# A change to a kernel

A Trainium2 kernel in Tile for eight cores. Each change is traced through the code before it is run; then its result is given, and at the end why.

## The inputs

From the reference program:

~~~python
kernel_name = 'mk_adaln_d1_jaxref_r4_0bc225'
~~~

The reference program's inputs, by name, type and shape, before any split over the cores:

~~~text
L0_attn_x: bfloat16 [8, 2048, 256]
L0_attn_w_qkv: bfloat16 [256, 1536]
L0_attn_b_qkv: bfloat16 [1536]
L0_attn_w_fc: bfloat16 [512, 256]
L0_attn_b_fc: bfloat16 [256]
L0_attn_gamma: bfloat16 [256]
L0_attn_beta: bfloat16 [256]
L0_ffn_W_r: bfloat16 [256, 256]
L0_ffn_W_k: bfloat16 [256, 256]
L0_ffn_W_v: bfloat16 [256, 256]
L0_ffn_mu_r: bfloat16 [256]
L0_ffn_mu_k: bfloat16 [256]
L0_c: bfloat16 [8, 256]
L0_wmod: bfloat16 [256, 1536]
~~~

## The kernel

This version passes the check below.

~~~python
import concourse.bass as bass
from concourse import mybir
from concourse.libnrt import PhysicalAddress, get_dma_mask_from_physical, logical_to_physical_core_id
BF = mybir.dt.bfloat16
F32 = mybir.dt.float32
A = mybir.ActivationFunctionType
O = mybir.AluOpType
AX = mybir.AxisListType
ET = mybir.EngineType
ALL = ("core_a", "core_b", "hbm")
NP = 8
NARM = 512
DL = 0.25
def input_shard_spec():
    return {"L0_attn_x": (ALL, None, None), "L0_c": (ALL, None)}
def kernel(tc, ins, outs):
    nc = tc.nc
    V, S, G, PE = nc.vector, nc.scalar, nc.gpsimd, nc.tensor
    out = outs[0]
    x = ins["L0_attn_x"]
    xv = x[0].rearrange("(b j p) d -> b p j d", p=128, j=2)
    xq = x[0].rearrange("(q j p) d -> q p j d", p=128, j=4)
    ov = out.rearrange("b (u j p) d -> u p b j d", p=128, j=2)
    with tc.sbuf_pool(name="cst", bufs=1) as cst, tc.sbuf_pool(name="wk", bufs=3) as wk, \
            tc.sbuf_pool(name="wk6", bufs=6) as wk6, \
            tc.psum_pool(name="ps", bufs=1) as ps:
        def C(shape, dt, name):
            return cst.tile(shape, dt, name=name)
        def P(shape, dt, name, tag, bufs):
            return ps.tile(shape, dt, name=name, tag=tag, bufs=bufs)
        X = [C([128, 4, 256], BF, f"X{q}") for q in range(4)]
        XH = [C([128, 2, 258], BF, f"XH{b}") for b in range(8)]
        XB = [C([128, 2, 256], BF, f"XB{b}") for b in range(8)]
        XT = [C([128, 2, 512], BF, f"XT{q}") for q in range(4)]
        H = [C([128, 2, 2 + 256], BF, f"H{u}") for u in range(NP)]
        every = [C([128, 7, 2, 256], BF, f"ev{u}") for u in range(NP)]
        mine = [C([128, 2, 256], BF, f"mine{u}") for u in range(NP)]
        row = lambda n: ins[n].rearrange("(o n) -> o n", o=1)
        nc.sync.dma_start(out=X[0][:, 0:2], in_=xv[0])
        nc.sync.dma_start(out=X[0][:, 2:4], in_=xv[1])
        for q in range(1, 4):
            nc.sync.dma_start(out=X[q][:], in_=xq[q])
        crow = C([1, 256], BF, "crow")
        S.dma_start(out=crow[:], in_=ins["L0_c"][:, :])
        brow = C([1, 1536], BF, "brow")
        S.dma_start(out=brow[:], in_=row("L0_attn_b_qkv"))
        bfc = C([1, 256], BF, "bfc")
        S.dma_start(out=bfc[:], in_=row("L0_attn_b_fc"))
        wm = ins["L0_wmod"].rearrange("(k p) n -> p k n", p=128)
        wmA = C([128, 2, 512], BF, "wmA")
        nc.sync.dma_start(out=wmA[:], in_=wm[:, :, 0:512])
        wmB = C([128, 2, 1024], BF, "wmB")
        nc.sync.dma_start(out=wmB[:], in_=wm[:, :, 512:1536])
        wqkv = C([128, 2, 1536], BF, "wqkv")
        nc.sync.dma_start(out=wqkv[:], in_=ins["L0_attn_w_qkv"].rearrange("(k p) n -> p k n", p=128))
        wfc = C([128, 4, 256], BF, "wfc")
        nc.sync.dma_start(out=wfc[:], in_=ins["L0_attn_w_fc"].rearrange("(k p) n -> p k n", p=128))
        gbb = C([128, 2, 256], BF, "gbb")
        for i, n in enumerate(("L0_attn_gamma", "L0_attn_beta")):
            nc.sync.dma_start(out=gbb[:, i, :], in_=row(n).broadcast_to([128, 256]))
        mu_rows = C([1, 2, 256], BF, "mu_rows")
        nc.sync.dma_start(out=mu_rows[:, 0, :], in_=row("L0_ffn_mu_r"))
        nc.sync.dma_start(out=mu_rows[:, 1, :], in_=row("L0_ffn_mu_k"))
        wf = []
        for n in ("W_r", "W_k", "W_v"):
            t = C([128, 2, 256], BF, n)
            nc.sync.dma_start(out=t[:], in_=ins[f"L0_ffn_{n}"].rearrange("(k p) n -> p k n", p=128))
            wf.append(t)
        man = tc.manual_schedule(engines={ET.PE, ET.Activation, ET.DVE, ET.Pool})
        man.__enter__()
        ones = C([128, 512], BF, "ones")
        V.memset(ones[:], 1.0)
        hcol = C([128, 4], BF, "hcol")
        V.memset(hcol[:, 0:1], 0.5)
        V.memset(hcol[:, 1:2], -1.0 / 256)
        V.memset(hcol[:, 2:3], 1.0 / (256 * DL))
        mhalf = C([128, 2], F32, "mhalf")
        V.memset(mhalf[:], -0.5)
        for b in range(8):
            V.memset(XH[b][:, :, 256:258], 1.0)
        V.memset(H[0][:, :, 0:2], 0.0)
        ident = C([128, 128], BF, "ident")
        G.memset(ident[:], 0.0)
        G.affine_select(out=ident[:], in_=ident[:], pattern=[[-1, 128]], compare_op=O.not_equal,
                        fill=1.0, base=0, channel_multiplier=1)
        bqb, bkb = C([33, 512], BF, "bqb"), C([33, 512], BF, "bkb")
        G.memset(bqb[:], 0.0)
        G.memset(bkb[:], 0.0)
        ab = C([128, 4, 128], BF, "ab")
        V.memset(ab[:], 0.0)
        jrow = C([128, 2], F32, "jrow")
        S.activation(jrow[:], mhalf[:], A.Tanh)
        def fill(n, tag="pt"):
            w = P([128, 512], F32, "fill", tag, 2)
            for _ in range(n):
                PE.matmul(w[:], ones[:, 0:128], ones[:], start=True, stop=True)
        gp = [P([128, 512], F32, f"g{k}", "pa", 2) for k in range(2)]
        sts = [C([128, 2, 6], F32, f"st{b}") for b in range(8)]
        mvs = [C([128, 2, 2], F32, f"mv{b}") for b in range(8)]
        ves = [C([128, 2], F32, f"ve{b}") for b in range(8)]
        nms = [C([128, 2], F32, f"nm{b}") for b in range(8)]
        rss = [C([128, 2], F32, f"rs{b}") for b in range(8)]
        nbs = [C([128, 2], F32, f"nb{b}") for b in range(8)]
        def xt(t):
            return X[t // 4][:, t % 4, :]
        def bn(t):
            V.bn_stats(sts[t // 2][:, t % 2, :], xt(t))
        def ag(b):
            for j in range(2):
                V.bn_aggr(mvs[b][:, j, :], sts[b][:, j, :])
        def vn(b):
            V.tensor_scalar(ves[b][:], mvs[b][:, :, 1], 1e-5, None, O.add)
            V.tensor_scalar(nms[b][:], mvs[b][:, :, 0], -1.0, None, O.mult)
            G.tensor_tensor(rss[b][:], ves[b][:], mhalf[:], O.pow)
            if b != 6:
                G.tensor_tensor(nbs[b][:], nms[b][:], rss[b][:], O.mult)
        def apply_act(t):
            b, j = t // 2, t % 2
            S.activation(XH[b][:, j, 0:256], xt(t), A.Identity, bias=nbs[b][:, j:j + 1], scale=rss[b][:, j:j + 1])
        def apply_dve(t):
            b, j = t // 2, t % 2
            V.tensor_scalar(XH[b][:, j, 0:256], xt(t), mvs[b][:, j, 0:1], rss[b][:, j:j + 1], O.subtract, O.mult)
        def gram(t):
            b, j = t // 2, t % 2
            for k in range(2):
                PE.matmul(gp[k][:, k * 128:257], XH[b][:, j, k * 128:(k + 1) * 128], XH[b][:, j, k * 128:257], start=t == 0, stop=t == 15)
        def xtr(q, tag="pt"):
            r = []
            for k in range(2):
                tp = P([128, 512], BF, "tpx", tag, 2)
                for j in range(4):
                    PE.transpose(tp[:, j * 128:(j + 1) * 128], XH[2 * q + j // 2][:, j % 2, k * 128:(k + 1) * 128], ident[:])
                r.append(tp)
            return r
        def xev(q, r, eng):
            for k in range(2):
                if eng[k] == "a":
                    S.activation(XT[q][:, k, :], r[k][:], A.Copy, bias=DL)
                else:
                    V.tensor_scalar(XT[q][:, k, :], r[k][:], DL, None, O.add)
        fill(9)
        ccol = P([128, 2], F32, "ccol", "pv", 1)
        for k in range(2):
            PE.matmul(ccol[:, k:k + 1], crow[:, k * 128:(k + 1) * 128], hcol[0:1, 0:1], start=True, stop=True)
        fill(1)
        th = C([128, 2], F32, "thc")
        sl = C([128, 2], F32, "sl")
        shl = C([128, 2, 4], BF, "shl")
        mc = C([128, 4], F32, "mc")
        ca1 = C([128, 2], F32, "ca1")
        sahl = C([128, 2, 4], BF, "sahl")
        uc = C([128, 2], F32, "uc")
        E = C([128, 2, 256], BF, "E")
        krow = C([1, 256], BF, "krow")
        V.memset(krow[:], 1.0 / (256 * DL))
        S.activation(th[:], ccol[:], A.Tanh)
        bn(0)
        bn(1)
        ag(0)
        bn(2)
        vn(0)
        bn(3)
        ag(1)
        apply_act(0)
        apply_act(1)
        bn(4)
        vn(1)
        bn(5)
        V.scalar_tensor_tensor(sl[:], th[:], 1.0, ccol[:], O.add, O.mult)
        ag(2)
        V.tensor_copy(shl[:, :, 0], sl[:])
        bn(6)
        V.tensor_tensor(shl[:, :, 1], sl[:], shl[:, :, 0], O.subtract)
        V.tensor_scalar(shl[:, :, 2], shl[:, :, 0], -DL, None, O.mult)
        vn(2)
        bn(7)
        ag(3)
        for t in range(2, 6):
            apply_act(t)
        bqf, bkf = C([1, 512], F32, "bqf"), C([1, 512], F32, "bkf")
        bps = [P([128, 512], F32, nm, "pk", 2) for nm in ("bq", "bk")]
        gz = P([128, 2, 256], F32, "gz", "pr", 1)
        gram(0)
        fill(1)
        gram(1)
        fill(1)
        gram(2)
        fill(1)
        PE.matmul(bps[0][:], ones[0:1, 0:128], brow[:, 0:512], start=True, stop=False)
        gram(3)
        PE.matmul(bps[1][:], ones[0:1, 0:128], brow[:, 512:1024], start=True, stop=False)
        mcp = P([128, 4, 2], F32, "mcp", "pv", 1)
        for a in range(4):
            for k in range(2):
                PE.matmul(mcp[:, a, :], wmA[:, k, a * 128:(a + 1) * 128], shl[:, k, 0:2], start=k == 0, stop=k == 1)
        bn(8)
        vn(3)
        bn(9)
        ag(4)
        V.tensor_reduce(mc[:], mcp[:], AX.X, O.add)
        bn(10)
        vn(4)
        V.tensor_scalar(ca1[:], mc[:, 2:4], 1.0, None, O.add)
        V.tensor_copy(sahl[:, :, 0], mc[:, 0:2])
        bn(11)
        ag(5)
        V.tensor_tensor(sahl[:, :, 1], mc[:, 0:2], sahl[:, :, 0], O.subtract)
        V.scalar_tensor_tensor(uc[:], ca1[:], -DL, mc[:, 0:2], O.mult, O.add)
        V.tensor_scalar(uc[:], uc[:], 1.0 / (256 * DL), None, O.mult)
        V.tensor_scalar(E[:, 0, :], ones[:, 0:256], uc[:, 0:1], None, O.mult)
        bn(12)
        vn(5)
        bn(13)
        ag(6)
        wkp, wqd = C([128, 2, 512], BF, "wkp"), C([128, 2, 512], BF, "wqd")
        def wscale(dst, off, k):
            V.tensor_scalar(dst[:, k, :], wqkv[:, k, off:off + 512], ca1[:, k:k + 1], None, O.mult)
        V.tensor_scalar(E[:, 1, :], ones[:, 0:256], uc[:, 1:2], None, O.mult)
        bn(14)
        vn(6)
        bn(15)
        ag(7)
        vn(7)
        gabs, gsg = C([128, 2, 256], F32, "gabs"), C([128, 2, 256], F32, "gsg")
        g2 = C([128, 2, 256], F32, "g2")
        wfm = C([128, 4], F32, "wfm")
        jk4 = C([128, 256], BF, "jk4")
        wfcc = C([128, 4, 256], BF, "wfcc")
        def wmean(p):
            V.tensor_scalar(jk4[:], wfc[:, p, :], 1.0 / 256, 0.0, O.mult, O.add, accum_out=wfm[:, p:p + 1])
        def gate(i):
            V.scalar_tensor_tensor(g2[:, i, :], gabs[:, i, :], 0.5, gsg[:, i, :], O.max, O.mult)
        wscale(wkp, 512, 0)
        apply_dve(12)
        apply_dve(13)
        wscale(wkp, 512, 1)
        apply_dve(15)
        work = []
        for i, o in ((0, 0), (1, 768)):
            for n in range(4):
                k, h = n // 2, n % 2
                work.append(lambda i=i, o=o, n=n, k=k, h=h: PE.matmul(gz[:, i, :], shl[:, k, h:h + 1].broadcast_to([128, 128]),
                                                                     wmB[:, k, o:o + 256], start=n == 0, stop=n == 3))
        for w, off in ((0, 0), (1, 512)):
            for k in range(2):
                for h in range(2):
                    work.append(lambda w=w, off=off, k=k, h=h: PE.matmul(bps[w][:], sahl[:, k, h:h + 1].broadcast_to([128, 128]),
                                                                        wqkv[:, k, off:off + 512], start=False, stop=k == 1 and h == 1))
        for t in range(4, 8):
            if t > 5:
                apply_act(t)
            gram(t)
            for _ in range(2):
                work.pop(0)()
        for t in range(8, 12):
            apply_act(t)
        S.activation(gabs[:], gz[:], A.Abs, scale=2.0)
        apply_act(14)
        V.tensor_scalar(gsg[:], gz[:], 0.0, 0.5, O.is_ge, O.subtract)
        gate(0)
        for t in range(8, 16):
            gram(t)
            work.pop(0)()
        S.activation(bqb[32:33, :], bps[0][32:33, :], A.Copy)
        fill(1)
        gs = C([128, 2, 258], BF, "gs")
        V.tensor_copy(gs[:, 0, 0:257], gp[0][:, 0:257])
        S.activation(gs[:, 1, 128:257], gp[1][:, 128:257], A.Copy)
        S.activation(bkb[0:1, :], bps[1][0:1, :], A.Copy)
        S.activation(bqf[:], bps[0][0:1, :], A.Copy)
        tb = P([128, 128], BF, "tb", "pt", 2)
        PE.transpose(tb[:], gs[:, 0, 128:256], ident[:])
        wmean(0)
        V.tensor_copy(gs[:, 1, 0:128], tb[:])
        wscale(wqd, 0, 0)
        wscale(wqd, 0, 1)
        wmean(1)
        tsb = C([128, 2, 512], BF, "tsb")
        tz = {}
        for m in (1, 0):
            t = tz[m] = P([128, 512], F32, "tz", "pt", 2)
            for k in range(2):
                PE.matmul(t[:], gs[:, k, m * 128:(m + 1) * 128], wkp[:, k, :], start=k == 0, stop=k == 1)
        rws = []
        for w in (wqd, wkp):
            rw = P([128, 512], F32, "rw", "pa", 2)
            for k in range(2):
                PE.matmul(rw[:], gs[:, k, 256:257].broadcast_to([128, 128]), w[:, k, :], start=k == 0, stop=k == 1)
            rws.append(rw)
        S.activation(tsb[:, 1, :], tz[1][:], A.Copy)
        V.tensor_copy(tsb[:, 0, :], tz[0][:])
        S.activation(bkf[:], bps[1][0:1, :], A.Copy, scale=2048.0)
        V.tensor_copy(bqb[0:1, :], rws[0][0:1, :])
        S.activation(bkb[32:33, :], rws[1][32:33, :], A.Copy)
        for k in range(2):
            V.scalar_tensor_tensor(E[:, k, k * 128:(k + 1) * 128], ident[:], ca1[:, k:k + 1],
                                   E[:, k, k * 128:(k + 1) * 128], O.mult, O.add)
        wmean(2)
        wmean(3)
        gg, gbeta = C([128, 256], BF, "gg"), C([128, 256], BF, "gbeta")
        G.tensor_tensor(gbeta[:], gbb[:, 1, :], g2[:, 0, :], O.mult)
        G.tensor_tensor(gg[:], gbb[:, 0, :], g2[:, 0, :], O.mult)
        def xb(b):
            for j in range(2):
                G.tensor_tensor(XB[b][:, j, :], xt(2 * b + j), gbeta[:], O.add)
        xb(0)
        xb(1)
        for p in range(4):
            G.tensor_scalar(wfcc[:, p, :], wfc[:, p, :], wfm[:, p:p + 1], None, O.subtract)
        xb(2)
        xb(3)
        rr = P([128, 512], F32, "rr", "pr", 1)
        for _ in range(2):
            PE.matmul(rr[:], ones[:, 0:128], ones[:], start=True, stop=True)
        scp = P([128, 4, 64], F32, "scp", "pv", 1)
        hs = [(p, h, slice(p * 128 + h * 64, p * 128 + h * 64 + 64), scp[h * 64:h * 64 + 64, p, :]) for p in range(4) for h in range(2)]
        for p, h, c, o in hs:
            for k in range(2):
                PE.matmul(o, wqd[:, k, c], tsb[:, k, c], start=p == 0 and k == 0, stop=False)
        for p, h, c, o in hs:
            PE.matmul(o, bqb[:, c], bkb[:, c], start=False, stop=False)
        for p, h, c, o in hs:
            PE.matmul(o, bqf[:, c], bkf[:, c], start=False, stop=p == 3)
        tv = []
        for h2 in range(2):
            t = P([128, 2, 256], F32, "tv", "pt", 2)
            for i in range(2):
                c = slice(1024 + (2 * h2 + i) * 128, 1024 + (2 * h2 + i + 1) * 128)
                for k in range(2):
                    PE.matmul(t[:, i, :], wqkv[:, k, c], E[:, k, :], start=k == 0, stop=False)
                PE.matmul(t[:, i, :], brow[:, c], krow[:], start=False, stop=True)
            tv.append(t)
        PE.matmul(rr[:, 0:256], ones[0:1, 0:128], bfc[:], start=True, stop=False)
        for k in range(2):
            PE.matmul(rr[:, 0:256], shl[:, k, 0:1].broadcast_to([128, 128]), wmA[:, k, 0:256], start=False, stop=False)
            PE.matmul(rr[:, 0:256], shl[:, k, 2:3].broadcast_to([128, 128]), wmA[:, k, 256:512], start=False, stop=k == 1)
        r0 = xtr(0, "pk")
        fill(1, "pa")
        mq = C([128, 4], F32, "mq")
        cb1 = C([128, 2], F32, "cb1")
        mu, mu1 = C([128, 4], F32, "mu"), C([128, 4], F32, "mu1")
        wrc, wrp = C([128, 2, 256], BF, "wrc"), C([128, 2, 256], BF, "wrp")
        wkc, wkpv = C([128, 2, 256], BF, "wkc"), C([128, 2, 256], BF, "wkpv")
        wvf = C([128, 2, 256], BF, "wvf")
        def ffn_t(a, tag, bufs):
            t = P([128, 2, 256], BF, "tpf", tag, bufs)
            for k in range(2):
                for m in range(2):
                    PE.transpose(t[:, k, m * 128:(m + 1) * 128], wf[a][:, m, k * 128:(k + 1) * 128], ident[:])
            return t
        mx, ex = C([128, 4], F32, "mx"), C([128, 4, 64], F32, "ex")
        sm, rec = C([128, 4], F32, "sm"), C([128, 4], F32, "rec")
        V.tensor_reduce(mx[:], scp[:], AX.X, O.max)
        V.tensor_tensor(ex[:], scp[:], mx[:].unsqueeze(2).broadcast_to([128, 4, 64]), O.subtract)
        S.activation(ex[:], ex[:], A.Exp, scale=0.125)
        wvt = C([128, 4, 256], BF, "wvt")
        for h2 in range(2):
            S.activation(wvt[:, 2 * h2:2 * h2 + 2, :], tv[h2][:], A.Copy)
        V.tensor_reduce(sm[:], ex[:], AX.X, O.add)
        V.reciprocal(rec[:], sm[:])
        for h in range(2):
            r = slice(h * 64, h * 64 + 64)
            V.tensor_tensor(ab[r, :, r], ex[r], rec[r].unsqueeze(2).broadcast_to([64, 4, 64]), O.mult)
        rsum, rneg = C([128, 1], F32, "rsum"), C([128, 2], F32, "rneg")
        rrs = C([128, 256], F32, "rrs")
        S.activation(rrs[:], rr[:, 0:256], A.Copy, scale=1.0 / (256 * DL), accum_out=rsum[:])
        xev(0, r0, "aa")
        dic = C([128, 2, 256], F32, "dic")
        vts = C([128, 4, 256], BF, "vts")
        vps = []
        for h2 in range(2):
            vp = P([128, 2, 256], F32, "vp", "pa", 2)
            for i in range(2):
                PE.matmul(vp[:, i, :], ab[:, 2 * h2 + i, :], wvt[:, 2 * h2 + i, :], start=True, stop=True)
            vps.append(vp)
        V.tensor_scalar(rneg[:], ca1[:], rsum[:], -1.0 / 256, O.add, O.mult)
        V.tensor_scalar(dic[:, 0, :], rrs[:], rneg[:, 0:1], None, O.add)
        V.tensor_copy(vts[:, 0:2, :], vps[0][:])
        S.activation(vts[:, 2:4, :], vps[1][:], A.Copy)
        V.tensor_scalar(dic[:, 1, :], rrs[:], rneg[:, 1:2], None, O.add)
        for k in range(2):
            V.scalar_tensor_tensor(dic[:, k, k * 128:(k + 1) * 128], ident[:], ca1[:, k:k + 1],
                                   dic[:, k, k * 128:(k + 1) * 128], O.mult, O.add)
        msb = C([128, 2, 256], BF, "msb")
        mps = []
        for k in range(2):
            mp = P([128, 256], F32, "mp", "pk", 2)
            for p in range(4):
                PE.matmul(mp[:], vts[:, p, k * 128:(k + 1) * 128], wfcc[:, p, :], start=p == 0, stop=p == 3)
            mps.append(mp)
        for k in range(2):
            V.tensor_tensor(msb[:, k, :], mps[k][:], dic[:, k, :], O.add)
        sb_c = mq[:, 0:2]
        def ffn_pe():
            mcq = P([128, 16], F32, "mcq", "pv", 1)
            for a in range(4):
                for k in range(2):
                    PE.matmul(mcq[:, 2 * a:2 * a + 2], wmB[:, k, 256 + a * 128:256 + (a + 1) * 128], shl[:, k, 0:2], start=k == 0, stop=k == 1)
            for a in range(2):
                for k in range(2):
                    c = 8 + 2 * a + k
                    PE.matmul(mcq[:, c:c + 1], mu_rows[:, a, k * 128:(k + 1) * 128], ones[0:1, 0:1], start=True, stop=True)
            return mcq, ffn_t(1, "pk", 2), ffn_t(0, "pk", 2), ffn_t(2, "pr", 1)
        def ffn_small(mcq):
            V.tensor_reduce(mq[:], mcq[:, 0:8].rearrange("p (a b) -> p a b", b=2), AX.X, O.add)
            V.tensor_copy(mu[:], mcq[:, 8:12])
            V.tensor_scalar(mu1[:], mcq[:, 8:12], -1.0, 1.0, O.mult, O.add)
            V.tensor_scalar(cb1[:], mq[:, 2:4], 1.0, None, O.add)
        def ffn_w(a, t, wc, wp):
            for k in range(2):
                S.activation(wc[:, k, :], t[:, k, :], A.Copy, scale=mu[:, 2 * a + k:2 * a + k + 1])
            for k in range(2):
                V.tensor_scalar(wp[:, k, :], t[:, k, :], mu1[:, 2 * a + k:2 * a + k + 1], None, O.mult)
        def ffn_v(t):
            gate(1)
            for k in range(2):
                V.scalar_tensor_tensor(wvf[:, k, :], t[:, k, :], 0.5, g2[:, 1, :], O.mult, O.mult)
        x1s, pks, prs, kas, ths, pys, r1s, mv2s, r2s, sss, v1s, sts2 = ({} for _ in range(12))
        v2s, nm2s, nb2s, n2s, pts, krs, pvs, pds = ({} for _ in range(8))
        def stA_pe(u):
            q, j0 = u // 2, 2 * (u % 2)
            py = pys[u] = P([128, 2, 256], F32, "py", "pa", 2)
            for i in range(2):
                for k in range(2):
                    PE.matmul(py[:, i, :], XT[q][:, k, (j0 + i) * 128:(j0 + i + 1) * 128], msb[:, k, :], start=k == 0, stop=k == 1)
        def stA_sq(u):
            ss = sss[u] = wk.tile([128, 2], F32, name="ss")
            jk = wk.tile([128, 256], BF, name="jk")
            for i in range(2):
                S.activation(jk[:], pys[u][:, i, :], A.Square, scale=1.0 / 16, accum_out=ss[:, i:i + 1])
        def stA_eps(u):
            v1 = v1s[u] = wk.tile([128, 2], F32, name="v1")
            V.tensor_scalar(v1[:], sss.pop(u)[:], 1e-6, None, O.add)
        def stA_pow(u):
            r1 = r1s[u] = wk.tile([128, 2], F32, name="r1")
            G.tensor_tensor(r1[:], v1s.pop(u)[:], mhalf[:], O.pow)
        def stB_1(u):
            py, r1 = pys.pop(u), r1s.pop(u)
            t1 = wk.tile([128, 2, 256], BF, name="t1")
            x1 = x1s[u] = wk6.tile([128, 2, 256], BF, name="x1")
            st = sts2[u] = wk.tile([128, 2, 6], F32, name="st2")
            for i in range(2):
                V.scalar_tensor_tensor(t1[:, i, :], py[:, i, :], r1[:, i:i + 1], gg[:], O.mult, O.mult)
            for i in range(2):
                V.tensor_tensor(x1[:, i, :], t1[:, i, :], XB[u][:, i, :], O.add)
        def stB_2(u):
            for i in range(2):
                V.bn_stats(sts2[u][:, i, :], x1s[u][:, i, :])
        def stB_ag(u, i):
            if i == 0:
                mv2s[u] = wk.tile([128, 2, 2], F32, name="mv2")
            V.bn_aggr(mv2s[u][:, i, :], sts2[u][:, i, :])
        def stB_v(u):
            mv = mv2s[u]
            v2 = v2s[u] = wk.tile([128, 2], F32, name="v2")
            nm = nm2s[u] = wk.tile([128, 1], F32, name="nm2")
            V.tensor_scalar(v2[:], mv[:, :, 1], 1e-5, None, O.add)
            V.tensor_scalar(nm[:], mv[:, 1, 0:1], -1.0, None, O.mult)
        def stB_pow(u):
            r2 = r2s[u] = wk.tile([128, 2], F32, name="r2")
            nb = nb2s[u] = wk.tile([128, 1], F32, name="nb2")
            G.tensor_tensor(r2[:], v2s.pop(u)[:], mhalf[:], O.pow)
            G.tensor_tensor(nb[:], nm2s.pop(u)[:], r2[:, 1:2], O.mult)
        def stC_n2(u):
            n2 = n2s[u] = wk.tile([128, 2, 256], BF, name="n2")
            mv, r2, nb, x1 = mv2s.pop(u), r2s.pop(u), nb2s.pop(u), x1s[u]
            return (lambda: V.tensor_scalar(n2[:, 0, :], x1[:, 0, :], mv[:, 0, 0:1], r2[:, 0:1], O.subtract, O.mult),
                    lambda: S.activation(n2[:, 1, :], x1[:, 1, :], A.Identity, bias=nb[:], scale=r2[:, 1:2]))
        def stC_tr(u):
            n2 = n2s.pop(u)
            pt = pts[u] = P([128, 2, 256], BF, "pth", "pt", 2)
            for i in range(2):
                for k in range(2):
                    PE.transpose(pt[:, k, i * 128:(i + 1) * 128], n2[:, i, k * 128:(k + 1) * 128], ident[:])
        def stC_h(u):
            pt = pts.pop(u)
            if u >= NP - 2:
                V.tensor_scalar(H[u][:, 1, 2:258], pt[:, 1, :], cb1[:, 1:2], sb_c[:, 1:2], O.mult, O.add)
            for k in range(1 if u >= NP - 2 else 2):
                S.activation(H[u][:, k, 2:258], pt[:, k, :], A.Identity, bias=sb_c[:, k:k + 1], scale=cb1[:, k:k + 1])
        def stC_carry(u):
            if u + 1 < NP:
                G.tensor_copy(H[u + 1][:, :, 1:2], H[u][:, :, 257:258])
        def stD_k(u):
            pk = pks[u] = P([128, 2, 256], F32, "pk", "pk", 2)
            for d in range(2):
                n = 0
                for k in range(2):
                    for w, sh in ((wkc, 0), (wkpv, 1)):
                        PE.matmul(pk[:, d, :], w[:, k, d * 128:(d + 1) * 128], H[u][:, k, 2 - sh:258 - sh], start=n == 0, stop=n == 3)
                        n += 1
        def stD_relu(u):
            kr = krs[u] = wk.tile([128, 2, 256], BF, name="kr")
            S.activation(kr[:], pks.pop(u)[:], A.Relu)
        def stD_sq(u):
            kr = krs.pop(u)
            ka = kas[u] = wk.tile([128, 2, 256], BF, name="ka")
            (V if u >= NP - 2 else G).tensor_tensor(ka[:], kr[:], kr[:], O.mult)
        def stD_r(u):
            pr = prs[u] = P([128, 2, 256], F32, "pr", "pr", 1)
            for i in range(2):
                n = 0
                for k in range(2):
                    for w, sh in ((wrc, 0), (wrp, 1)):
                        a = 2 + i * 128 - sh
                        PE.matmul(pr[:, i, :], H[u][:, k, a:a + 128], w[:, k, :], start=n == 0, stop=n == 3)
                        n += 1
        def stD_tanh(u):
            th = ths[u] = wk.tile([128, 2, 256], BF, name="th")
            S.activation(th[:], prs.pop(u)[:], A.Tanh, scale=0.5)
        def stE_pe(u):
            ka = kas.pop(u)
            pv = pvs[u] = P([128, 2, 256], F32, "pv", "pv", 1)
            for i in range(2):
                for k in range(2):
                    PE.matmul(pv[:, i, :], ka[:, k, i * 128:(i + 1) * 128], wvf[:, k, :], start=k == 0, stop=k == 1)
        def stE_pd(u):
            pd = pds[u] = wk.tile([128, 2, 256], BF, name="pd")
            V.scalar_tensor_tensor(pd[:], ths.pop(u)[:], 1.0, pvs.pop(u)[:], O.add, O.mult)
        def stE_out(u):
            V.tensor_tensor(mine[u][:], pds.pop(u)[:], x1s.pop(u)[:], O.add)
        with tc.collective(replica_groups=[list(range(8))], shared_outs=[t[:] for t in every], sems=NP,
                           alternate_barrier_sems=True) as cc:
            def send(u):
                for arm in tc.SwitchCoreId([ET.Pool, ET.SP], n=NARM):
                    r = arm.logical % 8
                    if r == 0:
                        cc.wait_entry_barrier(synchronizes=[every[u][:]])
                        cc.wait_inc(cc.sems[u], 3 * 16 + 4 * 8, acquire=[every[u][:]])
                        nc.sync.dma_start(out=ov[u][:, 0], in_=mine[u][:])
                        for i in range(2):
                            nc.sync.dma_start(out=ov[u][:, 1:8, i], in_=every[u][:, :, i])
                    else:
                        root = logical_to_physical_core_id(arm.logical - r, arm.node_id_4, trn_type="TRN2")
                        pa = PhysicalAddress.from_phys(root, node_id=arm.node_id_4)
                        mask = get_dma_mask_from_physical(arm.pa.phys, root)
                        cc.remote_dma(every[u][:, r - 1], mine[u][:], remote_sem=cc.sems[u], pid=pa.pnc,
                                      routing_id=pa.rid, dma_engine_mask=mask)
            on = lambda u: 0 <= u < NP
            on = lambda u: 0 <= u < NP
            for i in range(NP + 3):
                a, b, c, d, e = i, i - 1, i - 2, i - 3, i - 4
                late = d >= NP - 2
                if on(c):
                    n2d, n2a = stC_n2(c)
                if on(a):
                    stA_pe(a)
                    stA_sq(a)
                if on(b):
                    stB_1(b)
                if on(c):
                    n2d()
                    n2a()
                if on(b):
                    stB_2(b)
                    stB_ag(b, 0)
                if on(d):
                    stD_k(d)
                    stD_relu(d)
                if on(a):
                    stA_eps(a)
                    stA_pow(a)
                if on(b):
                    stB_ag(b, 1)
                if on(d):
                    stD_sq(d)
                if on(e):
                    stE_pe(e)
                    stE_pd(e)
                if on(b):
                    stB_v(b)
                    stB_pow(b)
                if on(c):
                    stC_tr(c)
                    stC_h(c)
                    stC_carry(c)
                if on(e):
                    stE_out(e)
                    send(e)
                if on(d):
                    stD_r(d)
                    stD_tanh(d)
                if d == NP - 1:
                    stE_pe(d)
                    stE_pd(d)
                    stE_out(d)
                    send(d)
                if i < 3:
                    xev(i + 1, xtr(i + 1), "aa")
                if i == 0:
                    mcq, tk, tr_, tv_ = ffn_pe()
                    ffn_small(mcq)
                if i == 1:
                    ffn_w(1, tk, wkc, wkpv)
                if i == 2:
                    ffn_w(0, tr_, wrc, wrp)
                    ffn_v(tv_)
                if 4 <= i + 4 < NP:
                    xb(i + 4)
        man.__exit__(None, None, None)
~~~

## The check

Each version is built for the chip and then run in the instruction-level simulator with its race detector on. The run must end, and the outputs must be finite and agree with the reference within bounds. A version can fail by a data race, a semaphore race, a deadlock, NaN or inf, wrong values, a read of memory that it has not written, or a refusal by the build. The simulator fills memory that was never written with NaN and refuses most reads of bytes that still belong to an earlier tile. Tile gives a tile its slot at its first write; tiles of one tag take their slots in the order in which the code first writes them, while other ready work may be reordered; a deadlock over slots is found when the kernel is built.

## Change 1, to the kernel above

~~~diff
--- before.py
+++ after.py
@@ -275,6 +275,9 @@
         wscale(wqd, 0, 0)
         wscale(wqd, 0, 1)
         wmean(1)
+        for k in range(1):
+            V.scalar_tensor_tensor(E[:, k, k * 128:(k + 1) * 128], ident[:], ca1[:, k:k + 1],
+                                   E[:, k, k * 128:(k + 1) * 128], O.mult, O.add)
         tsb = C([128, 2, 512], BF, "tsb")
         tz = {}
         for m in (1, 0):
@@ -292,11 +295,10 @@
         S.activation(bkf[:], bps[1][0:1, :], A.Copy, scale=2048.0)
         V.tensor_copy(bqb[0:1, :], rws[0][0:1, :])
         S.activation(bkb[32:33, :], rws[1][32:33, :], A.Copy)
-        for k in range(2):
+        for k in range(1, 2):
             V.scalar_tensor_tensor(E[:, k, k * 128:(k + 1) * 128], ident[:], ca1[:, k:k + 1],
                                    E[:, k, k * 128:(k + 1) * 128], O.mult, O.add)
         wmean(2)
-        wmean(3)
         gg, gbeta = C([128, 256], BF, "gg"), C([128, 256], BF, "gbeta")
         G.tensor_tensor(gbeta[:], gbb[:, 1, :], g2[:, 0, :], O.mult)
         G.tensor_tensor(gg[:], gbb[:, 0, :], g2[:, 0, :], O.mult)
@@ -305,22 +307,15 @@
                 G.tensor_tensor(XB[b][:, j, :], xt(2 * b + j), gbeta[:], O.add)
         xb(0)
         xb(1)
-        for p in range(4):
-            G.tensor_scalar(wfcc[:, p, :], wfc[:, p, :], wfm[:, p:p + 1], None, O.subtract)
-        xb(2)
-        xb(3)
-        rr = P([128, 512], F32, "rr", "pr", 1)
-        for _ in range(2):
-            PE.matmul(rr[:], ones[:, 0:128], ones[:], start=True, stop=True)
         scp = P([128, 4, 64], F32, "scp", "pv", 1)
         hs = [(p, h, slice(p * 128 + h * 64, p * 128 + h * 64 + 64), scp[h * 64:h * 64 + 64, p, :]) for p in range(4) for h in range(2)]
         for p, h, c, o in hs:
-            for k in range(2):
-                PE.matmul(o, wqd[:, k, c], tsb[:, k, c], start=p == 0 and k == 0, stop=False)
+            PE.matmul(o, bqf[:, c], bkf[:, c], start=p == 0, stop=False)
         for p, h, c, o in hs:
-            PE.matmul(o, bqb[:, c], bkb[:, c], start=False, stop=False)
+            for k in range(2):
+                PE.matmul(o, wqd[:, k, c], tsb[:, k, c], start=False, stop=False)
         for p, h, c, o in hs:
-            PE.matmul(o, bqf[:, c], bkf[:, c], start=False, stop=p == 3)
+            PE.matmul(o, bqb[:, c], bkb[:, c], start=False, stop=p == 3)
         tv = []
         for h2 in range(2):
             t = P([128, 2, 256], F32, "tv", "pt", 2)
@@ -330,12 +325,12 @@
                     PE.matmul(t[:, i, :], wqkv[:, k, c], E[:, k, :], start=k == 0, stop=False)
                 PE.matmul(t[:, i, :], brow[:, c], krow[:], start=False, stop=True)
             tv.append(t)
+        rr = P([128, 512], F32, "rr", "pr", 1)
         PE.matmul(rr[:, 0:256], ones[0:1, 0:128], bfc[:], start=True, stop=False)
         for k in range(2):
             PE.matmul(rr[:, 0:256], shl[:, k, 0:1].broadcast_to([128, 128]), wmA[:, k, 0:256], start=False, stop=False)
             PE.matmul(rr[:, 0:256], shl[:, k, 2:3].broadcast_to([128, 128]), wmA[:, k, 256:512], start=False, stop=k == 1)
         r0 = xtr(0, "pk")
-        fill(1, "pa")
         mq = C([128, 4], F32, "mq")
         cb1 = C([128, 2], F32, "cb1")
         mu, mu1 = C([128, 4], F32, "mu"), C([128, 4], F32, "mu1")
@@ -353,6 +348,12 @@
         V.tensor_reduce(mx[:], scp[:], AX.X, O.max)
         V.tensor_tensor(ex[:], scp[:], mx[:].unsqueeze(2).broadcast_to([128, 4, 64]), O.subtract)
         S.activation(ex[:], ex[:], A.Exp, scale=0.125)
+        wmean(3)
+        gate(1)
+        for p in range(4):
+            G.tensor_scalar(wfcc[:, p, :], wfc[:, p, :], wfm[:, p:p + 1], None, O.subtract)
+        xb(2)
+        xb(3)
         wvt = C([128, 4, 256], BF, "wvt")
         for h2 in range(2):
             S.activation(wvt[:, 2 * h2:2 * h2 + 2, :], tv[h2][:], A.Copy)
@@ -409,10 +410,10 @@
         def ffn_w(a, t, wc, wp):
             for k in range(2):
                 S.activation(wc[:, k, :], t[:, k, :], A.Copy, scale=mu[:, 2 * a + k:2 * a + k + 1])
+        def ffn_wv(a, t, wc, wp):
             for k in range(2):
                 V.tensor_scalar(wp[:, k, :], t[:, k, :], mu1[:, 2 * a + k:2 * a + k + 1], None, O.mult)
         def ffn_v(t):
-            gate(1)
             for k in range(2):
                 V.scalar_tensor_tensor(wvf[:, k, :], t[:, k, :], 0.5, g2[:, 1, :], O.mult, O.mult)
         x1s, pks, prs, kas, ths, pys, r1s, mv2s, r2s, sss, v1s, sts2 = ({} for _ in range(12))
@@ -537,12 +538,11 @@
                         cc.remote_dma(every[u][:, r - 1], mine[u][:], remote_sem=cc.sems[u], pid=pa.pnc,
                                       routing_id=pa.rid, dma_engine_mask=mask)
             on = lambda u: 0 <= u < NP
-            on = lambda u: 0 <= u < NP
             for i in range(NP + 3):
                 a, b, c, d, e = i, i - 1, i - 2, i - 3, i - 4
-                late = d >= NP - 2
                 if on(c):
                     n2d, n2a = stC_n2(c)
+                    n2a()
                 if on(a):
                     stA_pe(a)
                     stA_sq(a)
@@ -550,7 +550,6 @@
                     stB_1(b)
                 if on(c):
                     n2d()
-                    n2a()
                 if on(b):
                     stB_2(b)
                     stB_ag(b, 0)
@@ -562,7 +561,9 @@
                     stA_pow(a)
                 if on(b):
                     stB_ag(b, 1)
-                if on(d):
+                if on(c):
+                    stC_tr(c)
+                if d >= NP - 2:
                     stD_sq(d)
                 if on(e):
                     stE_pe(e)
@@ -571,8 +572,10 @@
                     stB_v(b)
                     stB_pow(b)
                 if on(c):
-                    stC_tr(c)
                     stC_h(c)
+                if 0 <= d < NP - 2:
+                    stD_sq(d)
+                if on(c):
                     stC_carry(c)
                 if on(e):
                     stE_out(e)
@@ -585,16 +588,22 @@
                     stE_pd(d)
                     stE_out(d)
                     send(d)
-                if i < 3:
-                    xev(i + 1, xtr(i + 1), "aa")
                 if i == 0:
                     mcq, tk, tr_, tv_ = ffn_pe()
                     ffn_small(mcq)
+                    ffn_wv(1, tk, wkc, wkpv)
+                    ffn_w(1, tk, wkc, wkpv)
                 if i == 1:
-                    ffn_w(1, tk, wkc, wkpv)
+                    xev(1, xtr(1), "aa")
+                    fill(2)
+                    ffn_wv(0, tr_, wrc, wrp)
+                    ffn_w(0, tr_, wrc, wrp)
                 if i == 2:
-                    ffn_w(0, tr_, wrc, wrp)
                     ffn_v(tv_)
+                    xev(2, xtr(2), "aa")
+                    fill(3)
+                if i == 4:
+                    xev(3, xtr(3), "aa")
                 if 4 <= i + 4 < NP:
                     xb(i + 4)
         man.__exit__(None, None, None)
~~~

### Trace

1. Hunks in order.
 - `E[:, 0, 0:128]` update moves up to just after `wmean(1)`; the old loop keeps k=1 only.
 - `wmean(3)` leaves its place; `wfcc`, `xb(2)`, `xb(3)` leave theirs.
 - The two dummy `rr` matmuls go; `rr` (tag pr, 1 slot) is first written after `tv`.
 - `scp` (tag pv, 1 slot) gets its three passes reordered: bqf/bkf, then wqd/tsb, then bqb/bkb.
 - `fill(1, "pa")` goes.
 - `wmean(3)`, `gate(1)`, `wfcc`, `xb(2)`, `xb(3)` appear after the Exp; `gate(1)` leaves `ffn_v`.
 - `ffn_w` is split into ACT `ffn_w` and DVE `ffn_wv`.
 - In the loop: `n2a()` goes first, `stC_tr(c)` goes before `stE_pe`, the Pool `stD_sq` goes after `stC_h`, the DVE one stays early; a duplicate `on` and unused `late` go.
 - `xtr`/`xev` for q=1,2,3 move to i=1,2,4; `fill(2)`, `fill(3)` (tag pt) are added; `ffn_w` moves one trip earlier.

2. E. Both halves of E were filled by `V.tensor_scalar(E[:, 0, :], ones...` and `E[:, 1, :]`, long before, on DVE. `ident` comes from Pool and `ca1` from DVE, both earlier. The update is in place and adds to columns 0:128 for k=0 and 128:256 for k=1, once each. Could it run twice? `range(1)` plus `range(1, 2)` cover each k once. PE reads E only in `tv`, after both. Closed.

3. `scp` flags. `start=p == 0` now sits on the bqf pass. With p outer, the first two matmuls are (0,0) on partitions 0:64 and (0,1) on 64:128.
 The Trainium skill's PSUM page says `first_mm` clears the bits of the whole bank over the quadrants written. So (0,0) clears quadrants 0-1 and (0,1) clears quadrants 2-3. Does either clear something already accumulated? At that point nothing of `scp` exists but these outputs, in disjoint quadrants.
 Matmuls for p=1,2,3 find clear bits in columns 64p:64p+64 and overwrite. Then wqd k=0,1 adds, and bqb adds with `stop=p == 3`. Each (p,h) receives 1+2+1 matmuls, as before; only the fp32 summation order differs.

4. Operands of that first pass. `bqf` and `bkf` are written by ACT from `bps[0][0:1]` and `bps[1][0:1]`, both ahead in the code. The rows `bqb[0:1]`, `bkb[32:33]` come from `rws`, also ahead of the last pass. Could row-tile sizes conflict, K=1 then K=128, in one bank? PSUM writes land in issue order on PE as the same page states, but it warns about different row tiles at once. A K=1 operand occupies the row tile at partition 0 and K=128 covers all rows, that tile included, so the wide matmul uses the same row group and cannot run beside it as a disjoint row tile. Closed.

5. `rr`. Its earlier owner of the pr slot is `gz`, read by `gabs` and `gsg`, both long before. The first write is now `rr[:, 0:256]` with start=True; the only reader is `rr[:, 0:256]` into `rrs`. Are columns 256:512 ever read? No line does. Next in pr is `tv_` from `ffn_pe`, at i=0, after `rrs`.

6. Moved DVE and Pool work. `wfcc[:, 3]` needs `wfm[:, 3:4]`, written by `wmean(3)`, which now precedes the `wfcc` loop in the code. `wfcc` is read by `mps`, later. `gate(1)` reads `gabs[:, 1]` and `gsg[:, 1]`, both filled over all of gz, and writes `g2[:, 1]`, read by `ffn_v` at i=2. XB[2] and XB[3] are read by `stB_1(2)` at i=3 and `stB_1(3)` at i=4. All writers precede their readers.

7. pk and pa slots. pk: bps×2, r0×2 (freed by `xev(0, r0)`), mps×2 (freed by `msb`), tk, tr_, then pk(0) at i=3. tk is read at i=0 by `ffn_wv` then `ffn_w`; tr_ at i=1. Are DVE and ACT on one bank a collision? Tile orders any same-bank pair of two engines within a tensor, so ACT follows DVE. `mu` and `mu1` come from `ffn_small` just before. pa: rw×2, vp×2, then py; dropping the fill only shifts the rotation, and the vp tiles have readers before py.

8. pt slots, two of them. After tv×2 (read into `wvt`): i=1 tpx, tpx, fill; i=2 pth(0), tpx, tpx, fill; i=3 pth(1); i=4 pth(2), tpx, tpx; i=5 pth(3). Does PE ever need a slot freed by a later line that waits on PE? fill at i=1 waits for `xev(1)`, already issued on ACT; pth(0) and the tpx tiles at i=2 need slots freed by the second half of it, by fill, which has no reader and ends with PE, and by `stC_h(0)`, which reads pth(0). pth(1) at i=3 needs one freed by `xev(2)` or by fill at i=2. Every release lies earlier in code than the write that needs it, so no cycle forms.

9. XT timing. `stA_pe(u)` reads XT[u//2]: XT[1] at i=2, written at the end of i=1; XT[2] at i=4, written in i=2; XT[3] at i=6, written in i=4. No read of unwritten bytes.

10. Loop order. At i=2, c=0: `stC_n2` takes mv2, r2, nb2, x1, made at i=1 by stB. `n2a` writes n2 half 1 on ACT, `n2d` half 0 on DVE, then `stC_tr(0)` reads both; `stC_h(0)` follows. At i=5 (c=3, d=2, e=1), `stD_sq(2)` on Pool follows relu(2) and `stE_pe(1)` reads ka(1) from i=4. At i=9, d=6 squares on DVE. At i=10, d=7 squares on DVE before `stE_pe(6)`, and `stE_pe(7)` follows in the same trip; pv(7) waits for `stE_pd(6)`, already issued. Does the split lose a d? 0..5 and 6..7 cover all eight. d=-1 fails both tests.

11. Pool order and carry. `stC_carry(c)` still follows `stC_h(c)` and writes column 1 of H[c+1], read by `stD_k` two trips later. x1 lives from i=u+1 to u+4, four of six slots; n2, kr, ka and th span at most two trips of three slots. `send` is untouched and its Pool work keeps program order.

12. Weighing. Nothing found reaches a failure. The riskiest new access is the `scp` accumulation with start moved to the K=1 pass, closed by `start=p == 0` on the first pass in each quadrant pair. The pt rotation is second, closed by `xev` directly after each `xtr`. The forecast is that the version passes.

Verdict before the run: it passes the check (chance of passing: 91 in 100).

### Result

The version passed the check.

## Why change 1 passed

A near version read memory that it had not written, or went out of bounds:

~~~text
concourse.bass_interp.WorkerFailure: Worker process crashed during simulation: 1 (exit code 1), 2 (exit code 1), 3 (exit code 1), 4 (exit code 1), 5 (exit code 1), 6 (exit code 1), 7 (exit code 1), 8 (exit code 1)
Worker 1 raised RuntimeError: Attempt to read data for sbuf tensor wfm_409 (id: 137) accessed memory that's uninitialized
(The other workers' errors are in this exception's `raised`, and on stderr.)
~~~

From that version to this one:

~~~diff
--- before.py
+++ after.py
@@ -308,8 +308,4 @@
         xb(0)
         xb(1)
-        for p in range(4):
-            G.tensor_scalar(wfcc[:, p, :], wfc[:, p, :], wfm[:, p:p + 1], None, O.subtract)
-        xb(2)
-        xb(3)
         scp = P([128, 4, 64], F32, "scp", "pv", 1)
         hs = [(p, h, slice(p * 128 + h * 64, p * 128 + h * 64 + 64), scp[h * 64:h * 64 + 64, p, :]) for p in range(4) for h in range(2)]
@@ -355,4 +351,8 @@
         wmean(3)
         gate(1)
+        for p in range(4):
+            G.tensor_scalar(wfcc[:, p, :], wfc[:, p, :], wfm[:, p:p + 1], None, O.subtract)
+        xb(2)
+        xb(3)
         wvt = C([128, 4, 256], BF, "wvt")
         for h2 in range(2):
~~~

The easiest place to break was the move of `wmean(3)`. `wmean(p)` is the only writer of `wfm[:, p:p + 1]`, through `accum_out`, and the only reader of `wfm` is the Pool line `G.tensor_scalar(wfcc[:, p, :], wfc[:, p, :], wfm[:, p:p + 1], None, O.subtract)`.

In the near version that loop stood after `xb(1)`, while `wmean(3)` already stood after the Exp. Columns 0 to 2 had writers ahead of the loop, and p=3 read a column whose writer came later in the code. The message names `wfm_409` as uninitialized; it does not name the instruction, but this loop is the only reader of `wfm` and column 3 the only one still unfed, so the reader is the p=3 subtract. Tile follows a read to writes traced before it, so nothing made Pool wait for the later write.

The passing version places the loop below `wmean(3)` and `gate(1)`, so all four columns are written first. `wfcc` is first read by the `mps` matmuls and XB[2], XB[3] by `stB_1`, all further down. The deciding rule, that a read such as this subtract's needs an earlier write of its bytes, comes from the code and the check; the message confirms it. What the near version would give on a chip is not run.

The trace in hindsight. Step 6 decided it: "`wfcc[:, 3]` needs `wfm[:, 3:4]`, written by `wmean(3)`, which now precedes the `wfcc` loop in the code". That is the exact line order the near version lacked. The last step ranked the `scp` start flag and the pt rotation as the riskier places; the near run points to `wfm` instead. The recounted pt slots, XT trips and x1 lifetime hold. The pass settles the slot order, at the build, and the reordered `scp` sums, in simulation; it settles nothing about row tiles on a chip.

To carry over. When a writer of one column of a small statistics tile is moved later, check that every loop reading that tile by column, on another engine too, stands after the moved write in the code.
